# A change to a kernel

A Trainium2 kernel in raw Bass for eight cores. Each change is traced through the code before it is run; then its result is given, and at the end why.

## The kernel

This version passes the check below. Parts that the changes do not touch are left out, as marked.

~~~python
import numpy as np
import ml_dtypes
from contextlib import ExitStack
import concourse.bass as bass
import concourse.mybir as mybir
from concourse.bass_utils import run_bass_kernel_spmd
F32 = mybir.dt.float32
BF16 = mybir.dt.bfloat16
F16 = mybir.dt.float16
FP8 = mybir.dt.float8e4
I32 = mybir.dt.int32
I8 = mybir.dt.int8
# ... lines 13 to 21 left out
CX = 256
def build_nc(ttot=TTOT):
    NX = ttot // CX
    NP = NX
    NT = ttot // 128
# ... lines 27 to 186 left out
    TR = P[3][:, :].bitcast(BF16)
    XB = [P[0], P[1], P[2]]
    SA, SB, NUM, DEN = P[4], P[5], P[6], P[7]
# ... lines 190 to 192 left out
    UB = [P[1], P[2]]
# ... lines 194 to 241 left out
    s_s = sem("s_s")
# ... lines 243 to 266 left out
            if kind == "kq":
                xadd(("kq", c, n), kq_act, 16 * c + 2 * n + 2)
            elif kind == "v":
                xadd(("v", c, n), v_out, 4 * c + n + 1)
            elif c >= 2:
                xadd(("o", c - 2, n), o_out, 4 * (c - 2) + n + 1)
        if c == CM:
            for n in range(4):
                xadd(("m", 0, n), mod_ev, n + 1)
    OAFTER = (4, 6, 8, 10)
    for u in range(16):
        xadd(("f", 0, u), gelu_out, 2 * u + 2)
        if u in OAFTER:
            n = OAFTER.index(u)
            xadd(("o", NX - 2, n), o_out, 4 * (NX - 2) + n + 1)
    for n in range(4):
        xadd(("o", NX - 1, n), o_out, 4 * (NX - 1) + n + 1)
    puse = []
    pidx = {}
    P0B = [P[4], P[5], P[6], P[7]]
    p0free = [(at_mask, 8 * NX), (at_mask, 8 * NX), (at_num, 4 * NX), (at_rec, 4 * NX)]
    for c in range(1, NP):
        for u in range(16):
            pidx[("f", c, u)] = len(puse)
            puse.append((gelu_out, 32 * c + 2 * u + 2))
        for u in range(4):
            pidx[("p", c, u)] = len(puse)
            puse.append((pj_t, 4 * c + u + 1))
    xlast = [max(u for u in range(len(xuse)) if u % 3 == b) for b in range(3)]
    pfirst = [(pj_t, u + 1) for u in range(3)] + [xuse[u] for u in xlast]
    FCORD = list(range(16)) + list(range(24, 32)) + list(range(16, 24))
    PJPART = (0, 2, 3, 1)
    def hbt(c, j):
        return hb[(c % 4) * 2 + j]
    def x2_stored(c, j):
        return x2_st[2 * (c % 2) + j], 16 * (c // 2 + 1)
    bg = [[] for _ in range(NP)]
    stats = [("stat", w, b) for w in range(3) for b in range(64)]
# ... lines 305 to 318 stand in the diff
    def share(steps, chunks, room):
        done = 0
        for k, c in enumerate(chunks):
            upto = len(steps) * sum(room[:k + 1]) // sum(room)
            bg[c].extend(steps[done:upto])
            done = upto
    share(stats, list(range(CS + 1)), [5] + [10] * CS)
    tch = list(range(CS + 1, CT + 1))
    share(tern, tch, [6 if c in MODC else 10 for c in tch])
    bgflat = [st for c in range(NP) for st in bg[c]]
    bgbase = [0]
    for c in range(NP):
        bgbase.append(bgbase[-1] + len(bg[c]))
    nterns = {}
    tcount = 0
    for q, st in enumerate(bgflat):
        if st[0] == "tern":
            nterns[q] = tcount
            tcount += 1
    def tern_slot(n):
        return n % 4 if n < NFIRST else n % 8
    def g_group(b):
        r, cc = b // 8, b % 8
        return 4 * (r % 4) + cc % 4, 2 * (r // 4) + cc // 4
    stored = [0] * 8
    n_store = []
    last_in = {}
    tern_free = []
    g_slots = {}
    for n in range(192):
        w, b = tern[n][1:]
        sl = tern_slot(n)
        free = []
        if sl in last_in:
            w0, b0 = tern[last_in[sl]][1:]
            if w0 or g_group(b0)[1] != 1:
                free.append((w8_st[sl], 16 * stored[sl]))
            if w0 == 0:
# ... lines 357 to 403 left out
    with nc.Block() as block:
        @block.sync
        def _(s):
# ... lines 407 to 563 left out
                if kind == "tern" and w == 0 and g_group(b)[1] == 3:
                    m = g_group(b)[0]
                    s.wait_ge(t_sum, 4 * m + 4)
                    for x in range(4):
                        s.dma_start(out=scr_g7[m % 4, :, GT1 + x, m // 4, :], in_=tt[x][:]
                                    ).then_inc(tt_st, 16)
            def bg_loads(qs):
                for q in qs:
                    if q >= 3:
                        s.wait_ge(prep_used, q - 2)
                    s.dma_start(out=prep[q % 3][:], in_=bg_src(bgflat[q])
                                ).then_inc(prep_in[q % 3], 16)
                    if q >= 3:
                        bg_store(q - 3)
                    if q >= 4:
                        g_store(q - 4)
            def x1_load(i):
                s.wait_ge(x1_st[i % 2], 16 * (i // 2 + 1))
                if i < 4:
                    last = (2 * NP - 2) % 4
                    s.wait_ge(pj_out, 4 * NP if i in (last, last + 1) else 4 * (NP - 1))
                else:
                    s.wait_ge(f_xq, i - 3)
                s.dma_start(out=x1r[i % 4][:], in_=scr_x1[128 * i:128 * (i + 1), :]
                            ).then_inc(x2_in[i % 4], 16)
            def x1_again(i):
                if i < 4:
                    s.wait_ge(f_xq, NT - 3 + i)
                else:
                    s.wait_ge(out_st[i % 4], 32 * (i // 4))
                s.dma_start(out=x1r[i % 4][:], in_=scr_x1[128 * i:128 * (i + 1), :]
                            ).then_inc(x2_in[i % 4], 16)
            def a_load(i, x):
                tile = 2 * i + x // 2
                s.wait_ge(pt_st[x % 2], 16 * (tile + 1))
                if i == 0:
                    s.wait_ge(f_u, 8 * NT - 12 + 4 * (x // 2))
                elif i == 1:
                    s.wait_ge(f_pq, 4 * NT - 2)
                else:
                    s.wait_ge(g_p, w_after(i - 2, (1, 2, 7, 4)[x]))
                s.dma_start(out=Ap[i % 2][x][:], in_=scr_p[tile, x % 2]
                            ).then_inc(a_in[i % 2], 16)
            for c in range(NP):
                parts = bg_parts(c)
                if c > 0 and c + 1 < NP:
                    x2_load(2 * (c + 1))
                    x2_load(2 * (c + 1) + 1)
                for j in range(2):
                    if c > 0:
                        s.wait_ge(x1_st[j], 16 * c)
                    else:
                        s.wait_ge(*x2_stored(NX - 1, j))
                    s.dma_start(out=xp[j][:], in_=xtile(2 * c + j)).then_inc(xp_in[j], 16)
# ... lines 618 to 623 stand in the diff
                        g_store(q)
                    s.wait_ge(row_st, 64)
                    for sl in range(8):
                        s.wait_ge(w8_st[sl], 16 * stored[sl])
                    s.wait_ge(tt_st, 64 * 16)
# ... lines 629 to 636 stand in the diff
                            s.dma_start(out=Uw[:, 2 * j + h, :, :], in_=scr_u8[j + 4 * h]
                                        ).then_inc(w_in[j], 16)
                    s.wait_ge(fc_mm, 32 * NP)
                    for j in range(2):
                        s.dma_start(out=G7[:, j], in_=scr_g7[j]).then_inc(w_in[j], 16)
                for pi in range(2, 6):
                    bg_loads(parts[pi])
                    for m in range(2):
                        if c == MODC[m] + 1 and pi == 5:
                            s.wait_ge(mod_fix, 17 + m)
                            s.dma_start(out=scr_mod[m:m + 1, :], in_=acc[0:1, :]
                                        ).then_inc(row_st, 16)
                    if pi % 2 == 1:
                        j = (pi - 2) // 2
                        i = 2 * c + j
# ... lines 652 to 657 stand in the diff
            def pt_store(tile, half):
                s.wait_ge(f_pT, 4 * tile + 2 * half + 2)
                s.dma_start(out=scr_p[tile, half], in_=pT[half][:]).then_inc(pt_st[half], 16)
            def dq_load(m):
                if m > 0:
                    s.wait_ge(t_sum, 64 + 4 * m)
                s.dma_start(out=dq[:], in_=scr_dq[:, m]).then_inc(dq_in, 16)
            def dt_store(m):
                s.wait_ge(t_sum, 64 + 4 * m + 4)
                s.dma_start(out=scr_dt[:, m], in_=dt[:]).then_inc(tt_st, 16)
            def d_load(g, group):
                if g == 0:
                    s.wait_ge(tt_st, TT0 + 16 * 16)
                s.wait_ge(g_p, 7 * (group + 1))
                for dst, src in (((DB11, scr_dq[:, :, 0, :]),),
                                 ((DT2, scr_dt[:, :, 1, :]), (DB21, scr_dq[:, :, 2, :])),
# ... lines 674 to 681 stand in the diff
                sums = DM0 <= i < DM0 + 8
                m = 2 * (i - DM0)
                if last:
                    for j in range(4):
                        x1_again(j)
                if sums:
                    dq_load(m)
                if last:
                    a_load(0, 0)
                    a_load(0, 1)
                    d_load(0, 4 * i)
                if i > 0:
                    pt_store(2 * i - 2, 0)
                if sums:
                    dt_store(m)
                    dq_load(m + 1)
                if i > 0:
                    pt_store(2 * i - 2, 1)
                if last:
                    a_load(0, 2)
                    a_load(0, 3)
                    d_load(1, 4 * i + 1)
                if i > 0:
                    pt_store(2 * i - 1, 0)
                if more:
                    x1_load(2 * i + 4)
                if last:
                    d_load(2, 4 * i + 2)
                if i > 0:
                    pt_store(2 * i - 1, 1)
                if more:
                    x1_load(2 * i + 5)
                if sums:
                    dt_store(m + 1)
                if last:
                    d_load(3, 4 * i + 3)
            for x in range(4):
                a_load(1, x)
# ... lines 720 to 727 left out
            for i in range(NT // 2):
                more = i + 2 < NT // 2
                if more:
# ... lines 731 to 733 left out
                if more:
# ... lines 735 to 737 left out
                if more:
# ... lines 739 to 741 left out
                if more:
# ... lines 743 to 884 left out
        def _(t):
            t.wait_ge(silu_done, 1)
            mb = [P[0], P[1], P[2], P[4]]
            for kc in range(KC):
                t.wait_ge(wm_in[kc % 3], 16 * (kc // 3 + 1))
                for n in range(4):
                    mm = t.matmul(out=mb[n][:], lhsT=siluc[:, kc:kc + 1].broadcast_to((128, 128)),
                                  rhs=wm[kc % 3][:, 512 * n:512 * (n + 1)],
                                  start=(kc == 0), stop=(kc == KC - 1))
                mm.then_inc(wm_used, 1)
            def tr_half(src, r):
                for kc in range(4 * r, 4 * r + 4):
                    o = (kc % 4) * CX
                    for j in range(2):
                        mm = t.transpose(out=TR[:, o + 128 * j:o + 128 * j + 128],
                                         in_=src[j][:, 128 * kc:128 * (kc + 1)],
                                         identity=ident[:])
                return mm
# ... lines 903 to 922 left out
            def attn_S(a):
# ... lines 924 to 929 left out
                for gi in range(4):
                    g = 4 * st + gi
                    for th, bank, done in ((0, SA, at_SA), (1, SB, at_SB)):
                        mm = t.matmul(out=bank[:, 128 * gi:128 * (gi + 1)],
# ... lines 934 to 936 left out
                        if gi == 3:
                            mm.then_inc(done, 1)
            def attn_ND(a):
# ... lines 940 to 953 left out
                for gi in range(4):
                    for th, smx in ((0, s0), (1, s1)):
                        mm = t.matmul(out=NUM[64 * th:64 * th + 64, 128 * gi:128 * (gi + 1)],
                                      lhsT=Vg[:, 16 * th + 4 * st + gi, :],
                                      rhs=smx[:, 128 * gi:128 * (gi + 1)], start=True, stop=True)
                mm.then_inc(at_nd, 1)
# ... lines 960 to 964 left out
            def o_use(c, n):
# ... lines 966 to 969 left out
                for kc in range(KC):
                    mm = t.matmul(out=bank[:], lhsT=amid[c % 2][:, kc, 128 * j:128 * (j + 1)],
                                  rhs=Wo[:, kc, 512 * hf:512 * (hf + 1)],
                                  start=(kc == 0), stop=(kc == KC - 1))
                mm.then_inc(o_mm, 1)
            def fc_use(c, u, bank):
                xt = xn2T[c % 2]
                for b in range(2):
                    oc = FCORD[2 * u + b]
# ... lines 979 to 986 left out
                    for kc in range(KC):
                        mm = t.matmul(out=bank[:, CX * b:CX * b + CX],
                                      lhsT=Wt[:, kc, f0:f0 + 128], rhs=xt[:, kc, :],
                                      start=(kc == 0), stop=(kc == KC - 1))
                    mm.then_inc(fc_mm, 1)
            for c in range(NX):
# ... lines 993 to 996 left out
                for sl, kind in enumerate(slots(c)):
# ... lines 998 to 1004 left out
                    if kind == "kq":
# ... lines 1006 to 1011 left out
                        for b in range(2):
                            fb = 2 * (n % 4) + b
                            for kc in range(KC):
                                if sl == 0 and b == 0 and kc == 4:
                                    t.wait_ge(ev_out, 8 * c + 8)
                                mm = t.matmul(out=bank[:, CX * b:CX * b + CX],
# ... lines 1018 to 1020 left out
                            mm.then_inc(kq_mm, 1)
                    elif kind == "v":
# ... lines 1023 to 1026 left out
                        for kc in range(KC):
                            mm = t.matmul(out=bank[:], lhsT=xt[:, kc, 128 * j:128 * (j + 1)],
                                          rhs=Wv[:, kc, 512 * hf:512 * (hf + 1)],
                                          start=(kc == 0), stop=(kc == KC - 1))
                        mm.then_inc(v_mm, 1)
# ... lines 1032 to 1076 left out
            def pj_mms(c, u, bank, kcs, first, last):
                j, n = u // 2, u % 2
                for kc in kcs:
                    mm = t.matmul(out=bank[:], lhsT=hid[:, (kc + 16) % 32, 128 * j:128 * (j + 1)],
                                  rhs=PJ[:, kc, 512 * n:512 * (n + 1)],
                                  start=(kc == first), stop=(kc == last))
                return mm
            t.wait_ge(gelu_out, 32)
            for k, r in enumerate(PJPART):
                t.wait_ge(pj_in[r], 16)
                if k == 1:
                    for n in range(4):
                        o_use(NX - 1, n)
                for u in range(4):
                    if k == 0:
                        t.wait_ge(*p0free[u])
                    mm = pj_mms(0, u, P0B[u], range(8 * r, 8 * r + 8), 0, 15)
                    if k == 3:
                        mm.then_inc(pj_mm, 1)
                        if u in (0, 2):
                            tr_p(1, u // 2)
            for c in range(1, NP):
                t.wait_ge(pev_out, 8 * c + 8)
                for u in range(16):
                    fc_use(c, u, pbank("f", c, u))
                    if c == CS + 1 and u == 9:
                        t.wait_ge(sum_step, 1)
                        t.matmul(out=P[7][:, 0:3], lhsT=onecol[:].broadcast_to((128, 128)),
                                 rhs=ptot[:], start=True, stop=True).then_inc(sum_mm, 1)
                for u in range(4):
                    for m in range(2):
                        if c == MODC[m] + 1 and u % 2 == 0:
                            if u == 0:
                                t.wait_ge(acc_step, 16 * (m + 1))
                            else:
                                t.wait_ge(mod_ev, 2 * m + 5)
                            t.matmul(out=P[7][:], lhsT=onecol[:].broadcast_to((128, 128)),
                                     rhs=acc[:, 256 * u:256 * u + 512], start=True, stop=True
                                     ).then_inc(mod_mm, 1)
                    bank = pbank("p", c, u)
                    if u == 0:
                        for q in range(8):
                            t.wait_ge(gelu_out, 32 * c + 4 * q + 4)
# ... lines 1120 to 1129 stand in the diff
                    if u < 2 and c + 1 < NP:
                        tr_p(c + 1, u)
            def tr_act(tile, half):
                hh = 2 * tile + half
                i, y = tile // 2, tile % 2
                t.wait_ge(f_pq, 8 * i + max(PQ[y, 2 * half], PQ[y, 2 * half + 1]))
                if i == NT // 2 - 1:
                    bank = LASTB[2 * y + half]
                    if 2 * y + half == 1:
                        t.wait_ge(pev_out, 8 * NP + NT)
                    elif y == 1:
                        t.wait_ge(f_p, 8 * NT)
                else:
                    bank = P[7]
                if hh == 0:
                    t.wait_ge(mod_ev, 8)
                else:
                    t.wait_ge(f_pT, 2 * hh)
                tr_pairs(bank, 0, pqb[y], 2 * half)
                tr_pairs(bank, 512, pqb[y], 2 * half + 1).then_inc(f_tp, 1)
            def g_product(bank, lhs, j, x, first=True):
                for r in range(4):
                    mm = t.matmul(out=bank[:], lhsT=lhs[:, r, :], rhs=G7[:, j, x, r, :],
                                  start=(first and r == 0), stop=(r == 3),
                                  skip_group_check=not first)
                mm.then_inc(g_p, 1)
            X, V, Z, W = WB[0]
            for i in range(NT // 2):
                XA, XB2 = XAB[i % 2]
                S1, S2, S3, S4 = S4x[i % 2]
                A11, A12, A22 = XA[:, 0:4, :], XA[:, 4:8, :], XB2[:, 4:8, :]
                more = i + 1 < NT // 2
                for j in range(4):
                    k = 4 * i + j
                    if j == 0:
                        t.wait_ge(pev_out, 8 * NP + 2 * i + 2)
                    if i == 0:
                        t.wait_ge(w_in[j], 48)
# ... lines 1168 to 1170 left out
                    if i > 0 and j == 1:
                        tr_act(2 * i - 2, 0)
                    elif i > 0 and j == 3:
                        tr_act(2 * i - 1, 1)
                    if j == 0:
                        t.wait_ge(s_s, 4 * i + 2)
# ... lines 1177 to 1184 left out
                    if j == 0:
                        t.wait_ge(s_s, 4 * i + 3)
# ... lines 1187 to 1193 left out
                    if j == 0:
                        t.wait_ge(s_s, 4 * i + 4)
# ... lines 1196 to 1199 left out
                    if i > 0 and j == 2:
                        tr_act(2 * i - 1, 0)
                    for y in range(4):
                        l = 4 * k + y
                        if l >= 2:
                            t.wait_ge(f_p, l - 1)
                        else:
                            t.wait_ge(pj_t, 4 * NP - 1 + l)
                        for kc in range(KC):
                            mm = t.matmul(out=UB[l % 2][:], lhsT=(XA, XB2)[y // 2][:, kc, :],
                                          rhs=Uw[:, 2 * j + y % 2, kc, :],
                                          start=(kc == 0), stop=(kc == KC - 1))
                        mm.then_inc(f_u, 1)
                        if more and j == 3 and y == 0:
                            tr_xq(2 * i + 2)
                            tr_xq(2 * i + 3)
                        if i > 0 and j == 1 and y == 1:
                            tr_act(2 * i - 2, 1)
            def product(bank, lhs, rhs, first=True):
                for m in range(16):
                    mm = t.matmul(out=bank[:], lhsT=lhs[:, m, :], rhs=rhs[:, m, :],
                                  start=(first and m == 0), stop=(m == 15),
                                  skip_group_check=not first)
                mm.then_inc(g_p, 1)
            for i in range(NT // 2):
                b = i % 2
                n = 64 * (i // 2 + 1)
                A11, A12, S3, A22, S1, S2, S4 = Ap[b]
                X, V, Z, W = WB[b]
                t.wait_ge(a_in[b], n)
                if i == 0:
                    t.wait_ge(w_in[0], 48 + 16)
                    t.wait_ge(f_sg, 4 * NG - 3)
                elif i == 1:
                    t.wait_ge(f_p, 8 * NT)
                    t.wait_ge(f_pT, 4 * NT)
                else:
                    t.wait_ge(f_y, 4 * (i - 2) + 1)
                product(X, A11, DB11)
                t.wait_ge(s_s, 2 * NT + 4 * i + 3)
                if i == 0:
                    t.wait_ge(w_in[1], 48 + 32)
                    t.wait_ge(f_c, 4 * NG - 1)
# ... lines 1243 to 1253 stand in the diff
                    t.wait_ge(f_c, 4 * NG + 3 * (i - 2) + 1)
                product(W, S1, DT1)
                if i == 0:
                    t.wait_ge(f_c, 4 * NG)
                    tr_act(NT - 2, 1)
                elif i >= 2:
                    t.wait_ge(f_c, 4 * NG + 3 * (i - 2) + 3)
# ... lines 1261 to 1272 stand in the diff
        def _(v):
            v.memset(ones64[:], 1.0)
            v.memset(onecol[:], 1.0)
            v.memset(epsc[:], EPS)
            v.memset(halfc[:], -0.5).then_inc(init_done, 1)
            def ln_stats(i):
                c, j = i // 2, i % 2
                v.wait_ge(x_in[j], 16 * (c + 1))
                if c > 0:
                    v.wait_ge(ln_ag2, 2 * (c - 1) + j + 1)
                v.bn_stats(out=sts[j][:, 0, :], in_=xr[j][:, 0:512])
                v.bn_stats(out=sts[j][:, 1, :], in_=xr[j][:, 512:1024]).then_inc(ln_st, 1)
            def ln_aggr(i):
                j = i % 2
                v.wait_ge(ln_st, i + 1)
                if i >= 2:
                    v.wait_ge(ln_rs, i - 1)
                    v.wait_ge(ln_t, i - 1)
                v.bn_aggr(out=mv[j][:], in_=sts[j][:]).then_inc(ln_ag, 1)
            def ln_center(i):
                c, j = i // 2, i % 2
                if c >= 4:
                    v.wait_ge(*x2_stored(c - 4, j))
                v.wait_ge(ln_ag, i + 1)
                v.scalar_tensor_tensor(out=hbt(c, j)[:], in0=xr[j][:], scalar=mv[j][:, 0:1],
                                       in1=g1[:], op0=ALU.subtract, op1=ALU.mult
                                       ).then_inc(ln_t, 1)
            def ln_scale(i):
                c, j = i // 2, i % 2
                v.wait_ge(ln_rs, i + 1)
                v.wait_ge(ln_t, i + 1)
                v.scalar_tensor_tensor(out=hbt(c, j)[:], in0=hbt(c, j)[:], scalar=rs[j][:],
                                       in1=sa[:], op0=ALU.mult, op1=ALU.add).then_inc(ln_h, 1)
            def ln_stats2(i):
                c, j = i // 2, i % 2
                v.wait_ge(ln_h, i + 1)
                v.bn_stats(out=sts[j][:, 0, :], in_=hbt(c, j)[:, 0:512])
                v.bn_stats(out=sts[j][:, 1, :], in_=hbt(c, j)[:, 512:1024]).then_inc(ln_st2, 1)
# ... lines 1311 to 1597 left out
            def bg_step(q):
# ... lines 1599 to 1621 left out
                else:
# ... lines 1623 to 1629 left out
                    if n == NFIRST:
# ... lines 1631 to 1668 left out
            def y_stats(tl):
                y = tl % 2
                xs = x1r[tl % 4]
                v.wait_ge(x2_in[tl % 4], 8 * NP + 16 * (tl // 4 + 1))
                if tl >= 2:
                    v.wait_ge(ln_ag, LN0 + tl - 1)
                v.bn_stats(out=yst[y][:, 0, :], in_=xs[:, 0:512])
                v.bn_stats(out=yst[y][:, 1, :], in_=xs[:, 512:1024]).then_inc(ln_st, 1)
# ... lines 1677 to 1690 left out
            def y_max(tl):
                y = tl % 2
                v.wait_ge(y_h, 2 * tl + 2)
                if tl >= 2:
                    v.wait_ge(f_sc, 6 * (tl - 1))
                v.tensor_reduce(out=fm_[y][:], in_=x1r[tl % 4][:], axis=AX, op=ALU.max,
                                apply_absolute_value=True).then_inc(f_sc, 1)
            def y_factors(tl):
                y = tl % 2
                v.wait_ge(f_sc, 6 * tl + 1)
                v.tensor_scalar(out=fm_[y][:], in0=fm_[y][:], scalar1=1e-5, scalar2=None, op0=ALU.max
                                ).then_inc(f_sc, 1)
                v.wait_ge(f_sc, 6 * tl + 2)
                v.reciprocal(out=fr_[y][:], in_=fm_[y][:]).then_inc(f_sc, 1)
                v.tensor_scalar(out=gs[:, tl:tl + 1], in0=fm_[y][:], scalar1=mw[:, 0:1],
                                scalar2=1.0 / 127.0, op0=ALU.mult, op1=ALU.mult).then_inc(f_sc, 1)
                v.tensor_scalar(out=us[:, tl:tl + 1], in0=fm_[y][:], scalar1=mw[:, 1:2],
                                scalar2=1.0 / 127.0, op0=ALU.mult, op1=ALU.mult).then_inc(f_sc, 1)
                v.wait_ge(f_sc, 6 * tl + 3)
                if tl >= 2:
                    v.wait_ge(f_xq, tl - 1)
                v.tensor_scalar(out=fs_[y][:], in0=fr_[y][:], scalar1=127.0, scalar2=None,
                                op0=ALU.mult).then_inc(f_sc, 1)
            def x_sum(i, x):
                XA, XB2 = XAB[i % 2]
                S1, S2, S3, S4 = S4x[i % 2]
                if x == 0:
# ... lines 1718 to 1722 left out
                    v.tensor_tensor(out=S1[:], in0=XB2[:, 0:4, :], in1=XB2[:, 4:8, :], op=ALU.add
                                    ).then_inc(s_s, 1)
                elif x == 1:
                    v.wait_ge(s_s, 4 * i + 1)
                    v.tensor_tensor(out=S2[:], in0=S1[:], in1=XA[:, 0:4, :], op=ALU.subtract
                                    ).then_inc(s_s, 1)
                elif x == 2:
                    v.tensor_tensor(out=S3[:], in0=XA[:, 0:4, :], in1=XB2[:, 0:4, :],
                                    op=ALU.subtract).then_inc(s_s, 1)
                else:
                    v.wait_ge(s_s, 4 * i + 2)
                    v.tensor_tensor(out=S4[:], in0=XA[:, 4:8, :], in1=S2[:], op=ALU.subtract
                                    ).then_inc(s_s, 1)
            for c in range(NP):
                parts = bg_parts(c)
                i0, i1 = 2 * (c + 1), 2 * (c + 1) + 1
                nxt = c + 1 < NP
                if c == 0:
                    x2_pb(0)
                    x2_pb(1)
                else:
                    if nxt:
                        p_obias(i0)
                        p_obias(i1)
                        p_stats(i0)
                        p_stats(i1)
                        p_aggr(i0)
                        p_aggr(i1)
                    for q in parts[0]:
                        bg_step(q)
                    if nxt:
                        p_nbias(i0)
                        p_nbias(i1)
                    for q in parts[1]:
                        bg_step(q)
                    if c == CS + 1:
                        v.wait_ge(sum_mm, 1)
                        v.tensor_scalar(out=mw[:], in0=P[7][:, 0:3], scalar1=1.0 / float(D * INNER),
                                        scalar2=1e-5, op0=ALU.mult, op1=ALU.max
                                        ).then_inc(sum_step, 1)
                        v.wait_ge(sum_step, 2)
                        v.reciprocal(out=rw[:], in_=mw[:]).then_inc(sum_step, 1)
                        v.wait_ge(sum_step, 3)
                if nxt:
                    x2_pb(i0)
                    x2_pb(i1)
                else:
                    for step in (y_stats, y_aggr, y_nbias):
                        step(0)
                        step(1)
                for u in range(4):
# ... lines 1774 to 1787 stand in the diff
                    v.wait_ge(prep_used, bgbase[c + 1])
                    v.tensor_reduce(out=ptot[:], in_=psums[:, :].rearrange("p (w b) -> p w b", w=3),
                                    axis=AX, op=ALU.add).then_inc(sum_step, 1)
            def e_sum(k):
                v.wait_ge(g_p, 7 * k + 2)
                v.wait_ge(f_e, 2 * k + 1)
                v.tensor_tensor(out=gE[k % 2][:], in0=WB[0][1][:], in1=gE[k % 2][:], op=ALU.add
                                ).then_inc(f_c, 1)
            def h_sum(k):
                v.wait_ge(g_p, 7 * k + 4)
                v.wait_ge(f_c, 4 * k + 1)
                if k > 0:
                    v.wait_ge(f_po, 2 * k)
                v.tensor_tensor(out=gH[:], in0=WB[0][2][:], in1=gE[k % 2][:], op=ALU.add
                                ).then_inc(f_c, 1)
            def c12_sum(k):
                v.wait_ge(g_p, 7 * k + 6)
                v.wait_ge(f_po, 2 * k + 1)
                v.tensor_tensor(out=gK[:], in0=WB[0][1][:], in1=gK[:], op=ALU.add
                                ).then_inc(f_c, 1)
            def c21_sum(k):
                v.wait_ge(g_p, 7 * k + 7)
                v.wait_ge(f_c, 4 * k + 2)
                v.wait_ge(f_po, 2 * k + 1)
                v.tensor_tensor(out=gE[k % 2][:], in0=WB[0][2][:], in1=gH[:], op=ALU.add
                                ).then_inc(f_c, 1)
            def p_block(k, y):
                i, n = k // 4, k % 4 + 4 * (y % 2)
                l = 4 * k + y
                v.wait_ge(f_sg, l + 1)
                v.wait_ge(f_u, l + 1)
                if i > 0:
                    v.wait_ge(f_pq, 8 * (i - 1) + PQ[y // 2, n // 2])
                if k == 0:
                    v.wait_ge(pj_mm, 4 * NP)
                v.tensor_tensor(out=pb_[y // 2][:, 512 * n:512 * (n + 1)],
                                in0=(gS, gK, gE[k % 2], gF)[y][:], in1=UB[l % 2][:], op=ALU.mult
                                ).then_inc(f_p, 1)
# ... lines 1826 to 1849 left out
            def a_sum(i, x):
                A11, A12, A21, A22, S1, S2, S4 = Ap[i % 2]
                if x == 0:
# ... lines 1853 to 1859 left out
                    v.tensor_tensor(out=S1[:], in0=A21[:], in1=A22[:], op=ALU.add
                                    ).then_inc(s_s, 1)
                elif x == 1:
                    v.tensor_tensor(out=A21[:], in0=A11[:], in1=A21[:], op=ALU.subtract
                                    ).then_inc(s_s, 1)
                elif x == 2:
                    v.wait_ge(s_s, 2 * NT + 4 * i + 1)
                    if i >= 2:
                        v.wait_ge(g_p, w_after(i - 2, 6))
                    v.tensor_tensor(out=S2[:], in0=S1[:], in1=A11[:], op=ALU.subtract
                                    ).then_inc(s_s, 1)
                else:
                    v.wait_ge(s_s, 2 * NT + 4 * i + 3)
# ... lines 1873 to 1876 left out
                    v.tensor_tensor(out=S4[:], in0=A12[:], in1=S2[:], op=ALU.subtract
                                    ).then_inc(s_s, 1)
# ... lines 1879 to 1895 left out
                v.wait_ge(g_p, w_after(i, 2))
                d_out(4 * i + 1, X, 2 * i, 0)
                v.wait_ge(g_p, w_after(i, 5))
                v.wait_ge(w_u, 3 * i + 1)
                v.tensor_tensor(out=u4[:], in0=W[:], in1=u2[:], op=ALU.add).then_inc(w_u, 1)
                v.wait_ge(g_p, w_after(i, 7))
                v.tensor_tensor(out=u3[:], in0=Z[:], in1=u2[:], op=ALU.add).then_inc(w_u, 1)
                v.wait_ge(w_u, 3 * i + 3)
                v.tensor_tensor(out=ct[:], in0=W[:], in1=u3[:], op=ALU.add).then_inc(f_c, 1)
                v.wait_ge(f_c, 4 * NG + 3 * i + 1)
                d_out(4 * i + 2, ct, 2 * i + 1, 1)
                if i + 1 < NT // 2:
                    for x in range(4):
                        a_sum(i + 1, x)
                v.wait_ge(g_p, w_after(i, 3))
                v.wait_ge(w_u, 3 * i + 2)
                v.tensor_tensor(out=ct[:], in0=V[:], in1=u4[:], op=ALU.add).then_inc(f_c, 1)
                v.wait_ge(f_c, 4 * NG + 3 * i + 2)
                d_out(4 * i + 3, ct, 2 * i, 1)
                v.wait_ge(g_p, w_after(i, 4))
                v.tensor_tensor(out=ct[:], in0=Z[:], in1=u3[:], op=ALU.add).then_inc(f_c, 1)
                v.wait_ge(f_c, 4 * NG + 3 * i + 3)
                d_out(4 * i + 4, ct, 2 * i + 1, 0)
            for i in range(NT // 2):
                k = 4 * i
                ta, tb = 2 * i + 2, 2 * i + 3
                more = i + 1 < NT // 2
                e_sum(k)
                if i > 0:
                    p_block(k - 1, 3)
                    p_max(k - 1, 2)
                h_sum(k)
                if i > 0:
                    p_max(k - 1, 3)
                c12_sum(k)
                c21_sum(k)
                if i > 0:
                    p_scale(2 * i - 1)
# ... lines 1934 to 1945 stand in the diff
                if more:
                    y_aggr(ta)
                    y_aggr(tb)
                c12_sum(k + 1)
                c21_sum(k + 1)
                p_block(k + 1, 0)
                p_max(k + 1, 0)
                if more:
                    y_nbias(ta)
                    y_nbias(tb)
                for y in range(1, 4):
                    p_block(k + 1, y)
                    p_max(k + 1, y)
                e_sum(k + 2)
                h_sum(k + 2)
                if more:
                    y_max(ta)
                c12_sum(k + 2)
                c21_sum(k + 2)
                if more:
                    y_factors(ta)
                for y in range(4):
                    p_block(k + 2, y)
                    p_max(k + 2, y)
                e_sum(k + 3)
                if more:
                    y_max(tb)
                h_sum(k + 3)
                if more:
                    y_factors(tb)
                c12_sum(k + 3)
                c21_sum(k + 3)
                for y in range(2):
                    p_block(k + 3, y)
                    p_max(k + 3, y)
                p_scale(2 * i)
                if more:
                    x_sum(i + 1, 0)
# ... lines 1984 to 1998 left out
        def _(a):
            a.wait_ge(cfm_in, 16)
            a.preload_act_table_set("silu_and_others")
# ... lines 2002 to 2059 left out
            a.preload_act_table_set("natural_log_exp_and_others")
# ... lines 2061 to 2099 left out
            a.preload_act_table_set("gelu_and_others")
            for c in range(NP):
                for u in range(16):
# ... lines 2103 to 2110 left out
                    for b in range(2):
                        oc = FCORD[2 * u + b]
# ... lines 2113 to 2158 left out
                a.activation(out=gF[:], in_=WB[0][3][:], func=AF.Identity).then_inc(f_e, 1)
            def silu11(k):
                a.wait_ge(g_p, 7 * k + 5)
                if k > 0:
                    a.wait_ge(f_p, 4 * k - 3)
                a.activation(out=gS[:], in_=WB[0][0][:], func=AF.Silu,
                             scale=gs[:, k // 4 * 2:k // 4 * 2 + 1]).then_inc(f_sg, 1)
            def silu_in(k, y):
                buf = (None, gK, gE[k % 2], gF)[y]
                if y == 1:
                    a.wait_ge(f_c, 4 * k + 3)
                elif y == 2:
                    a.wait_ge(f_c, 4 * k + 4)
                else:
                    a.wait_ge(f_po, 2 * k + 2)
                tl = k // 4 * 2 + y // 2
                a.activation(out=buf[:], in_=buf[:], func=AF.Silu, scale=gs[:, tl:tl + 1]
                             ).then_inc(f_sg, 1)
            def quant(tl, q):
                i, y = tl // 2, tl % 2
                a.wait_ge(f_M, 6 * tl + 6)
                if i > 0:
                    a.wait_ge(f_tp, 2 * (tl - 2) + q // 2 + 1)
                else:
                    a.wait_ge(x1_st[y], 16 * NP)
                a.activation(out=pqb[y][:, 1024 * q:1024 * (q + 1)],
                             in_=pb_[y][:, 1024 * q:1024 * (q + 1)], func=AF.Identity,
                             scale=pfac[y][:]).then_inc(f_pq, 1)
            def pT_part(tl, half, h):
                a.wait_ge(f_tp, 2 * tl + half + 1)
                if tl > 0:
                    a.wait_ge(pt_st[half], 16 * tl)
                else:
                    a.wait_ge(pj_out, 4 * NP)
                bank = P[7] if tl < NT - 2 else LASTB[2 * (tl % 2) + half]
                unpack(pT[half][:, 8 * h:8 * h + 8, :], bank, 256 * h).then_inc(f_pT, 1)
            def e1_copy(i):
                a.wait_ge(g_p, w_after(i, 1))
# ... lines 2197 to 2209 stand in the diff
                for j in range(4):
                    k = 4 * i + j
                    x_copy(k)
                    if i > 0:
                        if j == 0:
                            quant(ta - 2, 2)
                        else:
                            pT_part(*((ta - 2, 0), (ta - 2, 1), (tb - 2, 1))[j - 1], 0)
                    w_copy(k)
                    if i > 0:
                        if j == 0:
                            quant(ta - 2, 1)
                        else:
                            pT_part(*((ta - 2, 0), (ta - 2, 1), (tb - 2, 1))[j - 1], 1)
                    silu11(k)
                    if more and j == 3:
                        xq_tile(tb + 2)
                    for y in range(1, 4):
                        silu_in(k, y)
                    if i > 0 and j == 0:
                        quant(tb - 2, 0)
                        quant(tb - 2, 2)
                        quant(ta - 2, 3)
                    if j == 1:
                        if i > 0:
                            quant(tb - 2, 1)
                        if more:
                            xh_tile(ta + 2)
                            xh_tile(tb + 2)
                        if i > 0:
                            quant(tb - 2, 3)
                    if j == 2:
                        if i > 0:
                            pT_part(tb - 2, 0, 0)
                            pT_part(tb - 2, 0, 1)
                        if more:
                            xq_tile(ta + 2)
                    if j == 3:
                        if more:
                            xqT_tile(ta + 2)
                            xqT_tile(tb + 2)
                        quant(ta, 0)
# ... lines 2252 to 2299 left out
~~~

## The check

Each version is built for the chip and then run in the instruction-level simulator with its race detector on. The run must end, and the outputs must be finite and agree with the reference within bounds. A version can fail by a data race, a semaphore race, a deadlock, NaN or inf, wrong values, a read of memory that it has not written, or a refusal by the build. The simulator fills memory that was never written with NaN and refuses most reads of bytes that still belong to an earlier tile.

## Change 1, to the kernel above

~~~diff
--- before.py
+++ after.py
@@ -305,14 +305,14 @@
     ud = [("tern", w, b) for w in (1, 2) for b in range(64)]
     gq = [("tern", 0, 8 * (r + 4 * (y // 2)) + cc + 4 * (y % 2))
           for r in range(4) for cc in range(4) for y in range(4)]
-    NFIRST = 85
+    NFIRST = 74
     tern = ud[:NFIRST]
     rest = ud[NFIRST:]
     for m in range(16):
         tern += gq[4 * m:4 * m + 4]
         tern += rest[len(rest) * m // 16:len(rest) * (m + 1) // 16]
     CT = NP - 2
-    CS = (CT + 1) * 7 // 16
+    CS = (CT + 1) * 6 // 16
     MODC = [CS + 1, CS + 3]
     for m in range(2):
         bg[MODC[m]].extend([("mod", m + 1, kc * 2 + hf) for kc in range(8) for hf in range(2)])
@@ -618,6 +618,8 @@
                 bg_loads(parts[0])
                 bg_loads(parts[1])
                 if c == NP - 1:
+                    x1_load(0)
+                    x1_load(1)
                     for q in range(len(bgflat) - 4, len(bgflat)):
                         if q >= len(bgflat) - 3:
                             bg_store(q)
@@ -629,8 +631,6 @@
                     for t, r in ((sbt, 0), (cb1, 1), (gbt, 2)):
                         s.dma_start(out=t[:], in_=scr_mod[r:r + 1, :].partition_broadcast(128)
                                     ).then_inc(fb_in, 16)
-                    x1_load(0)
-                    x1_load(1)
                     s.wait_ge(fc_mm, 32 * (NP - 1) + 16)
                     for j in range(4):
                         for h in range(2):
@@ -652,6 +652,8 @@
                         s.wait_ge(pj_out, 4 * c + 2 * j + 2)
                         s.dma_start(out=scr_x1[128 * i:128 * (i + 1), :], in_=xp[j][:]
                                     ).then_inc(x1_st[j], 16)
+            x1_load(2)
+            x1_load(3)
             s.wait_ge(pj_mm, 4 * NP)
             for j in range(2, 4):
                 s.dma_start(out=G7[:, j], in_=scr_g7[j]).then_inc(w_in[j], 16)
@@ -674,8 +676,6 @@
                                  ((DT1, scr_dt[:, :, 0, :]), (DT3, scr_dt[:, :, 2, :])),
                                  ((DB22, scr_dq[:, :, 3, :]), (DT4, scr_dt[:, :, 3, :])))[g]:
                     s.dma_start(out=dst[:], in_=src).then_inc(w_in[g], 16)
-            x1_load(2)
-            x1_load(3)
             for i in range(NT // 2):
                 last = i == NT // 2 - 1
                 more = 2 * i + 4 < NT
@@ -1120,10 +1120,10 @@
                             mm = pj_mms(c, u, bank, FCORD[4 * q:4 * q + 4], FCORD[0], FCORD[31])
                     else:
                         if c == NP - 1 and u == 2:
-                            pj_mms(c, u, bank, FCORD[:24], FCORD[0], FCORD[31])
+                            pj_mms(c, u, bank, FCORD[:8], FCORD[0], FCORD[31])
                             tr_xq(0)
                             tr_xq(1)
-                            mm = pj_mms(c, u, bank, FCORD[24:], FCORD[0], FCORD[31])
+                            mm = pj_mms(c, u, bank, FCORD[8:], FCORD[0], FCORD[31])
                         else:
                             mm = pj_mms(c, u, bank, FCORD, FCORD[0], FCORD[31])
                     mm.then_inc(pj_mm, 1)
@@ -1243,11 +1243,10 @@
                 elif i >= 2:
                     t.wait_ge(f_c, 4 * NG + 3 * (i - 2) + 2)
                 product(V, S2, DT2)
-                if i == 0:
-                    tr_act(NT - 2, 0)
                 t.wait_ge(f_e, 2 * NG + i + 1)
                 product(X, A12, DB21, first=False)
                 if i == 0:
+                    tr_act(NT - 2, 0)
                     t.wait_ge(w_in[2], 48 + 32)
                     t.wait_ge(f_e, 2 * NG)
                 elif i >= 2:
@@ -1261,12 +1260,11 @@
                 product(Z, S3, DT3)
                 if i == 0:
                     tr_act(NT - 1, 0)
+                    tr_act(NT - 1, 1)
                     t.wait_ge(w_in[3], 48 + 32)
                 t.wait_ge(s_s, 2 * NT + 4 * i + 4)
                 t.wait_ge(w_u, 3 * i + 1)
                 product(V, S4, DB22)
-                if i == 0:
-                    tr_act(NT - 1, 1)
                 t.wait_ge(w_u, 3 * i + 3)
                 product(Z, A22, DT4)
         @block.vector
@@ -1774,14 +1772,16 @@
                     for m in range(2):
                         if c == MODC[m] + 1 and u % 2 == 0:
                             mod_finish(m + 1, u // 2)
+                    if c == NP - 1 and u == 0:
+                        y_max(0)
+                        y_factors(0)
                     pj_evac(c, u)
                     for q in parts[2 + u]:
                         bg_step(q)
                     if c == NP - 1 and u == 0:
-                        for tl in range(2):
-                            y_max(tl)
-                            y_factors(tl)
-                    if c == NP - 1 and u == 2:
+                        y_max(1)
+                        y_factors(1)
+                    if c == NP - 1 and u == 1:
                         for x in range(4):
                             x_sum(0, x)
                 if c == CS:
@@ -1934,12 +1934,14 @@
                 for y in range(2):
                     p_block(k, y)
                     p_max(k, y)
-                if more:
+                if more and i > 0:
                     y_stats(ta)
                 for y in range(2, 4):
                     p_block(k, y)
                     p_max(k, y)
                 e_sum(k + 1)
+                if i == 0:
+                    y_stats(ta)
                 if more:
                     y_stats(tb)
                 h_sum(k + 1)
@@ -2197,13 +2199,13 @@
                 if i > 0:
                     a.wait_ge(w_u, 3 * i - 2)
                 a.activation(out=e1[:], in_=WB[i % 2][0][:], func=AF.Identity).then_inc(f_e, 1)
-            a.preload_act_table_set("silu_and_others")
             xh_tile(0)
             xh_tile(1)
             xq_tile(0)
             xq_tile(1)
             xqT_tile(0)
             xqT_tile(1)
+            a.preload_act_table_set("silu_and_others")
             for i in range(NT // 2):
                 ta, tb = 2 * i, 2 * i + 1
                 more = i + 1 < NT // 2
~~~

### Trace

1. Hunks in order.
 - h1: `NFIRST` 85 to 74, `CS` factor 7 to 6; moves the stat, mod and tern steps between chunks, the slots `w8`, and `sum_step`/`acc_step` timing.
 - h2, h3: `x1_load(0)`, `x1_load(1)` move above the last `bg_store`/`row_st`/`w8_st`/`tt_st` waits on sync.
 - h4, h5: `x1_load(2)`, `x1_load(3)` move above `s.wait_ge(pj_mm, 4 * NP)`.
 - h6: in chunk NP-1, u 2, the split around `tr_xq(0)`, `tr_xq(1)` goes from 24 to 8 k-steps.
 - h7, h8: in the tail at i 0, `tr_act(NT-2, 0)` goes after the second X product; `tr_act(NT-1, 1)` goes before the V, S4 product.
 - h9: vector, chunk NP-1: `y_max(0)`, `y_factors(0)` before `pj_evac(c, 0)`; `x_sum(0, x)` at u 1 instead of u 2.
 - h10: vector, i 0: `y_stats(ta)` after `e_sum(k + 1)`.
 - h11: act: the silu table preload goes after the first xh/xq/xqT tiles.

2. h1, sizes. `TTOT` is not printed. With NP = 16 the old numbers fit: CT = 14, CS = 15*7//16 = 6, tern chunks 7..14, rooms 6,10,6,10,10,10,10,10 sum to 72, and 192*32//72 = 85, the old `NFIRST`. New: CS = 15*6//16 = 5, MODC = [6, 8], chunks 6..14, rooms sum to 82, and 192*32//82 = 74, the new `NFIRST`. So step n = 74 is the first tern of chunk 10 = MODC[1]+2, as n = 85 was of chunk 11 = 9+2. The relation of the change to eight slots with the second mod finish is kept exactly.

3. h1, lists. `ud[:74]` + 64 gq + 54 rest = 192, so `range(192)` holds. Slots: n = 73 gives 73%4 = 1, n = 74 gives 74%8 = 2, whose earlier tenant n = 70 is in `last_in`; then 3, 4, 5, 6, 7, 0, 1. Slots 4 to 7 have no earlier tenant in `last_in`; their first use is behind `if n == NFIRST:`, whose body is left out but is keyed on the name. `stored`, `tern_free` and `g_slots` are computed from the list. The gq groups are now separated by 3 or 4 rest steps instead of 2 or 3, so a tt group is reused no sooner. The last m ends in rest[50:54], so the last gq is at len-5: `g_store(q - 4)` at the last load covers it.

4. h1, sum and mod. The sum matmul is at `c == CS + 1 and u == 9`, its total at `c == CS`, and the mod matmuls at `MODC[m] + 1`, here 7 and 9. All are relative and at most 14. P[7] is used there by name; `pfirst` has six entries, so the chunk ring appears to have six banks, three from chunk 0's first three (P4, P5, P6) and three from the old ring. A shift by one chunk does not change which bank P[7] is.

5. h2, h3. `x1_load(0)` waits `x1_st[0]` >= 16 and, as last = 30%4 = 2, `pj_out` >= 60. Sync waited for `pj_out` 4*14+4 = 60 at the end of chunk 14, so nothing new blocks. Could the buffer still be read? `x2_in[i % 4]` is shared with the chunk loads (8*NP = 128 is eight loads of 16), which points to x1r[0], x1r[1] being the buffers of tiles 28 and 29, last used by chunk 14, and `s.wait_ge(pj_out, ... 4 * (NP - 1))` closes that. The waits jumped over concern prep, w8, tt and row stores; whether x1r overlaps any of those is in the left-out allocation. The vector wait is still 128+16 = 144, with one producer.

6. h4, h5. `x1_load(2)` waits `x1_st[0]` >= 32 and `pj_out` >= 64. Sync has just waited for `pj_out` 60+4 = 64 at pi 5. `pj_out` 64 implies `pj_mm` 64, so the jumped wait is implied.

7. h6. The first part runs kc 0..7 with start at FCORD[0]; the second runs FCORD[8:] with stop at FCORD[31]. The same bank accumulates with one start and one increment. Each k-step appears once.

8. h9, deadlock? Vector waits `y_h` >= 2 before `pj_evac(15, 0)`. Act reaches `xh_tile(0)` after the 32 gelus of chunk 15. Those need fc matmuls, whose ring banks are released by gelu_out or by `pj_t` up to 60, all before. `y_nbias(0)` precedes on vector, and the `fb_in` rows come from sync, which waits only for work of chunk 14 and earlier. So `y_h` comes. Then `pj_evac(15, 0)`, `y_max(1)`, `y_factors(1)`; f_sc still runs 1..6, 7..12 in the old order.

9. h9 with h6. At u 1 vector does `pj_evac(15, 1)` (`pj_mm` 62), then `x_sum(0, 0)`, which must see the transposed tiles. Tensor finishes u 0 and u 1 without vector (six-bank ring, earlier tenants are gelu uses), starts u 2, and after kc 7 does `tr_xq`, which needs act's xq tiles, which need f_sc 12: already reached at u 0. Act then runs `xqT_tile`, and `x_sum` goes on. No cycle: u 2's evacuation is not needed by any of these. S1 to S4 are now written while u 2 may still read hid and PJ; before, u 3 could still read the same hid half and PJ then. The first waits of `x_sum` are left out.

10. h7. The V product is followed by `t.wait_ge(f_e, 2 * NG + i + 1)`, then X, then `tr_act(30, 0)`. f_e comes from `e1_copy(0)`, which waits only for `w_after(0, 1)`, the first X product. Does act run `pT_part(30, 0)` before `e1_copy(0)`? If so, tensor would wait on act and act on f_tp. Act's tail is left out, so the order cannot be read. The first X product is three products earlier, which makes the copy a natural earlier step, but no printed line shows it.

11. h8. `tr_act(31, 1)` waits f_pT >= 126, met by `pT_part(31, 0)`, which needs f_tp of `tr_act(31, 0)`, issued just before, and `pt_st[0]` >= 496 from `pt_store(30, 0)`. None of these waits names product V. LASTB banks differ per half; `f_p, 8 * NT` is still waited for y 1. The i 1 products still wait f_pT 4*NT. Product order, and so `w_after`, is unchanged.

12. h10. For i 0 `more` is true, so `y_stats(2)` runs once, before `y_stats(3)`; the ln_st order is the same. `e_sum(1)` waits g_p 9 and f_e 3, neither of which needs tile 2's statistics.

13. h11. The first tiles now run under the gelu set. The printed scale and copy work uses `AF.Identity`; the Trainium skill's page "ScalarE: Activation LUTs" says cheap functions such as copy and identity are in every set. The body of `xh_tile` is left out. Silu is first used in the loop, after the preload.

14. Weighing. No printed line gives a fault. The riskiest new access is `x_sum(0, x)` at u 1, closed for progress by the f_sc and `tr_xq` chain of step 9; the early x1r[0] load is closed by `pj_out` 60. The remaining doubt is the act tail order in step 10, which would be a deadlock. The forecast is a pass.

Verdict before the run: it passes the check (chance of passing: 77 in 100).

### Result

The version failed with a data race.

~~~text
RaceCondition: Single-core race (core 0)
WRITE(Ap0_1_174) without proper synchronization with prior op READ(Ap0_1_174) which is DVE instruction #3179, but this WRITE is only synchronized with DVE instructions through #3178. The current op is SDMA packets on HWDGE queue of SP (qSPDynamicHW) engines 0,1,2,3,4,5,6,7,8,9,10,11,12,13,14,15 (#1301 on engine 0).
Prior Instruction I-32497 : DVE TensorTensor out=[dt.float16@Ap0_6_179_set:[[2048, 128], [1, 2048]]] in=[dt.float16@Ap0_1_174_set:[[2048, 128], [1, 2048]], dt.float16@Ap0_5_178_set:[[2048, 128], [1, 2048]]] op=AluOpType.subtract  update:S[s_s]++1
Current Instruction I-2770 :  SP DMACopy out=[dt.float16@Ap0_1_174_set:[[2048, 128], [1, 2048]]] in=[dt.float16@scr_p_set+2359296:[[2048, 128], [1, 2048]]] queue=qSPDynamicHW mode=Copy oob_is_err=True cce_op=AluOpType.bypass single_packet=False ant_dge_precooked=True  update:S[a_in0]+=16
~~~

## Trying a fix

The message sets an SP DMA write of `Ap0_1` against DVE #3179's read, with SP ordered only through #3178. The source offset 2359296 is 9 blocks of 128 * 2048, so tile 4, half 1: `a_load(2, 1)`. The read is `a_sum(0, 3)`, `S4 = A12 - S2`, the 68th `s_s`. The load waits for `w_after(0, 2)`, the A12 product, before which tensor has waited only for `s_s` 67. Before the change `tr_act(NT - 1, 1)` followed the `s_s` 68 wait, so its `f_tp`, through `pT_part` and likely a left-out `pt_store`, ordered SP behind S4. Hunk 8 lifted it above that wait. The load needs its own wait for `s_s` 68. That keeps both moved transposes, and holds for every i; A21's and A22's product waits already cover their sums.

~~~diff
--- before.py
+++ after.py
@@ -603,4 +603,6 @@
                 else:
                     s.wait_ge(g_p, w_after(i - 2, (1, 2, 7, 4)[x]))
+                    if x == 1:
+                        s.wait_ge(s_s, 2 * NT + 4 * (i - 2) + 4)
                 s.dma_start(out=Ap[i % 2][x][:], in_=scr_p[tile, x % 2]
                             ).then_inc(a_in[i % 2], 16)
~~~

`s_s` at 2 * NT + 4 * (i - 2) + 4 counts exactly the S4 subtraction that reads A12, and later increments come from the same vector queue. The A12 product already implies S2, and S4 follows it in `a_sum`, so a new cycle is unlikely, though S4's guard is left out. The main risk is another access that leaned on the old place of a transpose, hidden so far by this race. A pass is more likely than not. Chance of passing: 77 in 100.

The patched version passed the check.

The run confirms that ordering the A12 reload behind S4 cures the race; the patched version was not run on a chip. The wait stands for every i from 2, while the race shown was at i 2; whether later reloads need it is not shown. All hunks stay; the reload may no longer overlap S4. The last `pt_store` remains a guess at left-out lines. `a_load(2, 0)` has a like gap: its A11 product is issued before the wait for S2, which reads A11, and its order comes from elsewhere.

## Why change 1 failed

The rule comes from the message: a DMA's write needs synchronization with every earlier read of its bytes by a compute engine, whichever engine that is. A product's count on `g_p` vouches for vector's reads only as far as tensor had waited for them when it issued that product. In the passing kernel the reload's own waits did not cover S4 either; as far as the printed lines show, the detour through the last transpose protected it, and the store that would complete that detour is left out. A chip has no other ordering here either: engines run independently, so A12 could be overwritten under the read. How often that would happen was not measured.

The trace in hindsight. Step 11 stopped short. It asked whether the moved `tr_act(NT - 1, 1)` could block, and noted "None of these waits names product V", which holds but is no proof of order. It did not list the waits that the call used to follow.

No step visited the `a_load` waits for i = 2. They name a tensor product for each buffer, while `a_sum` also reads A12 on vector. That `w_after` is unchanged did not settle this.

The deadlock doubted in step 10 did not appear: the patched version keeps the moved `tr_act(NT - 2, 0)` and passed. Step 14 named `x_sum(0, x)` as the riskiest access, and the message concerns another buffer. Its "No printed line gives a fault" was too strong, because the waits of `a_load` and the new place of the call before the S4 wait are printed; they show the missing direct order, though not whether a left-out line on sync made up for it. Its forecast of a pass was wrong.

To carry over. When a call is moved above a semaphore wait on its own queue, list every later access that was ordered by that wait through the call's increments. For each reload of a buffer that two engines read, check that both readers are ordered before it, by its own waits or through other waits that its queue has already passed.
